# A change to a kernel

A Trainium2 kernel in Tile. Each change is traced through the code before it is run; then its result is given, and at the end why.

## The inputs

The reference program's inputs, by name, type and shape:

~~~text
x: float32 [16, 1024, 256]
adj: int32 [1024, 1024]
L0_gnn_mlp1_w: float32 [256, 512]
L0_gnn_mlp1_b: float32 [512]
L0_gnn_mlp2_w: float32 [512, 256]
L0_gnn_mlp2_b: float32 [256]
L0_gnn_W_fc: float32 [512, 512]
L0_gnn_a_fc: float32 [1024, 1]
L0_gnn_W_hand: float32 [256, 256]
L0_gnn_a_hand: float32 [512, 1]
L1_gnn_W: float32 [256, 256]
L1_gnn_a: float32 [512, 1]
~~~

## The kernel

This version passes the check below. Parts that the changes do not touch are left out, as marked.

~~~python
from contextlib import ExitStack
import concourse.bass as bass
import concourse.tile as tile
from concourse import mybir
from concourse._compat import with_exitstack
from concourse.masks import make_identity
F32 = mybir.dt.float32
BF16 = mybir.dt.bfloat16
I32 = mybir.dt.int32
U8 = mybir.dt.uint8
AF = mybir.ActivationFunctionType
OP = mybir.AluOpType
# ... lines 13 to 15 left out
HALF = 512
BIG = 1.0e30
EPS = 1e-5
SLOPE_A = 0.2
SLOPE_B = 0.01
from functools import partial
# ... lines 22 to 25 left out
def fast_path(ctx: ExitStack, tc: tile.TileContext, alarm, x, adj, w1, b1, w2, b2, w_fc, a_fc,
              w_hand, a_hand, w_l1, a_l1, out):
    nc = tc.nc
    NB, N, F = x.shape
    H = w1.shape[1]
    NT = N // P
    FC = F // P
    HC = H // P
    NH = N // HALF
    TH = HALF // P
    R = H + 2
    K = H + 1
    const = ctx.enter_context(tc.tile_pool(name="const", bufs=1))
    big = ctx.enter_context(tc.tile_pool(name="big", bufs=1))
    work = ctx.enter_context(tc.tile_pool(name="work", bufs=2))
    small = ctx.enter_context(tc.tile_pool(name="small", bufs=3))
    psum = ctx.enter_context(tc.tile_pool(name="psum", bufs=1, space=PSUM))
    dram = ctx.enter_context(tc.tile_pool(name="dram", bufs=1, space=bass.MemoryType.DRAM))
    def mm_psum(name):
        return psum.tile([P, HALF], F32, tag="mm", name=name, bufs=4)
    def tr_psum(name):
        return psum.tile([P, HALF], F32, tag="tr", name=name, bufs=2)
    def bc_psum(name):
        return psum.tile([P, NH * HALF], F32, tag="bc", name=name, bufs=1)
# ... lines 50 to 64 left out
    nc.gpsimd.affine_select(out=upto, in_=upto, pattern=[[1, P]], compare_op=OP.is_ge, fill=0.0,
                            base=0, channel_multiplier=-1)
    after = const.tile([P, P], F32, name="after")
    nc.vector.tensor_scalar(after, upto, -1.0, 1.0, op0=OP.mult, op1=OP.add)
    w1_sb = const.tile([P, FC, H], F32, name="w1_sb")
# ... lines 70 to 72 left out
    b2_sb = const.tile([P, FC], F32, name="b2_sb")
# ... lines 74 to 76 left out
    def attention_weight(src, vec, kc, fo, parts, name):
        per = fo // parts
        extra = 2 // parts
        lo = 0 if parts == 2 else extra
        t = const.tile([P, kc, parts, per + extra], F32, name=name)
        for g in range(parts):
            nc.sync.dma_start(
                t[:, :, g, lo:lo + per],
# ... lines 85 to 87 left out
        for s in range(2):
            col = t[:, :, s, per] if parts == 2 else t[:, :, 0, s]
            for c in range(kc):
                acc = small.tile([P, 2], F32, tag="wacc", name="wacc")
                for g in range(parts):
                    junk = work.tile([P, HALF], F32, tag="e1", name="wjunk")
                    nc.vector.scalar_tensor_tensor(
                        junk[:, :per], t[:, c, g, lo:lo + per], 1.0,
# ... lines 96 to 105 left out
    wh_sb = attention_weight(w_hand, a_hand, FC, F, 1, "wh_sb")
    wl_sb = attention_weight(w_l1, a_l1, FC, F, 1, "wl_sb")
    ones = const.tile([P, 1], F32, name="ones")
    nc.vector.memset(ones, 1.0)
    b2_less = const.tile([P, FC], F32, name="b2_less")
    for c in range(FC):
# ... lines 112 to 119 left out
    zero = work.tile([1, K], F32, tag="carry", name="zero", bufs=2)
# ... lines 121 to 128 left out
    def build_masks(t):
# ... lines 130 to 147 left out
    scatter_steps = []
    PAIR = 2 * P
    NQ = N // PAIR
    ATT = 8
    def at(lo, hi, steps):
        for i, step in enumerate(steps):
            table.append((lo + (hi - lo) * i / len(steps), len(table), step))
# ... lines 155 to 164 left out
    class Norm:
# ... lines 166 to 176 left out
        def root(self, h):
            r = self.rstd[:, h * TH:(h + 1) * TH]
            nc.gpsimd.tensor_scalar_add(r, self.mv[:, h * TH:(h + 1) * TH, 1], EPS)
            nc.gpsimd.tensor_tensor(r, r, power[:, :TH], OP.pow)
        def turn(self, t):
            h, u = divmod(t, TH)
            if self.hT is None:
                self.hT = big.tile([P, FC, N], F32, tag="hT", name=f"hT{self.name}", bufs=2)
            if u == 0:
                self.ps = [tr_psum(f"nt{self.name}_{h}_{c}") for c in range(FC)]
# ... lines 187 to 189 left out
            for c in range(FC):
                nc.tensor.transpose(self.ps[c][:, u * P:(u + 1) * P], hn[:, c * P:(c + 1) * P],
                                    ident)
            if u == TH - 1:
                for c in range(FC):
                    nc.scalar.activation(self.hT[:, c, h * HALF:(h + 1) * HALF], self.ps[c],
                                         AF.Relu)
        def stats_steps(self, h):
            return [partial(self.stats, t) for t in tiles(h)] + [partial(self.root, h)]
        def turn_steps(self, h):
            return [partial(self.turn, t) for t in tiles(h)]
    def half(h):
        return slice(h * TH, (h + 1) * TH)
    def tiles(h):
        return range(h * TH, (h + 1) * TH)
    class Masked:
# ... lines 206 to 210 left out
        def project(self, t):
# ... lines 212 to 217 left out
            for c in range(FC):
                nc.tensor.matmul(ps[:, :2 + F], lhsT=hT[:, c, t * P:(t + 1) * P],
                                 rhs=self.w_sb[:, c, 0, :], start=(c == 0), stop=(c == FC - 1))
            nc.scalar.copy(self.hm[:, t, :2 + F], ps[:, :2 + F])
        def extremes(self):
# ... lines 223 to 226 left out
        def vectors(self):
# ... lines 228 to 241 left out
            nc.scalar.activation(qwd[:, 0, :], g, AF.Exp, scale=slope - 1.0)
            nc.scalar.activation(qwd[:, 1, :], f2, AF.Exp, bias=top[:, 2:3], scale=1.0 - slope)
            nc.scalar.activation(qwd[:, 2, :], f2, AF.Exp, bias=top[:, 3:4], scale=slope)
            nc.vector.tensor_scalar_max(qwd[:, 1, :], qwd[:, 1, :], W_MIN)
            nc.vector.tensor_scalar_max(qwd[:, 2, :], qwd[:, 2, :], D_MIN)
        def row(self):
# ... lines 248 to 251 left out
        def scale(self, j):
            nc.scalar.activation(self.hm[:, j, 2:], self.hm[:, j, 2:], AF.Copy,
                                 scale=self.qwd[:, 2, j:j + 1])
# ... lines 255 to 261 left out
        def product(self, q, j):
# ... lines 263 to 268 left out
    class Gnn0(Masked):
        def finish(self, t, o_nat):
# ... lines 271 to 276 left out
            nc.scalar.activation(pos, ps[:, :F], AF.Relu, scale=rec)
# ... lines 278 to 285 left out
    class Gnn1(Masked):
        def finish(self, t, xt, b):
# ... lines 288 to 291 left out
            nc.scalar.activation(r, ps[:, :F], AF.Relu, scale=rec)
            nc.vector.tensor_add(xt[:, t, :], xt[:, t, :], r)
        def store(self, h, xt, b):
            nc.sync.dma_start(out[b, h * HALF:(h + 1) * HALF, :].rearrange("(t p) f -> p t f", p=P),
                              xt[:, h * TH:(h + 1) * TH, :])
    class Dense:
# ... lines 298 to 304 left out
        def mlp1(self, h, c, hT):
# ... lines 306 to 308 left out
            for kc in range(FC):
                nc.tensor.matmul(ps, lhsT=w1_sb[:, kc, c * P:(c + 1) * P],
                                 rhs=hT[:, kc, h * HALF:(h + 1) * HALF],
                                 start=(kc == 0), stop=(kc == FC - 1))
            nc.scalar.activation(self.resT[:, c, h * HALF:(h + 1) * HALF], ps, AF.Relu,
                                 bias=b1_sb[:, c:c + 1])
        def project(self, t, g):
# ... lines 316 to 327 left out
        def row(self):
# ... lines 329 to 343 left out
            self.ranks = small.tile([P, 3, NT], F32, tag="rank", name=f"rank_{b}")
            nc.gpsimd.memset(self.ranks[:, 0, :], 0.0)
            self.place = small.tile([P, NT], I32, tag="place", name=f"place_{b}")
        def rank(self, t):
            r2, rank = self.r2, self.ranks
            s = self.fs[:, 1, t:t + 1]
            junk = work.tile([P, N], U8, tag="junk", name=f"junk_{self.b}_{t}", bufs=1)
            if t:
                nc.vector.tensor_scalar(junk[:, :t * P], r2[:, :t * P], s, None, op0=OP.is_le,
                                        op1=OP.add, accum_out=rank[:, 0, t:t + 1])
            nc.vector.tensor_scalar(junk[:, t * P:], r2[:, t * P:], s, None, op0=OP.is_lt,
                                    op1=OP.add, accum_out=rank[:, 1, t:t + 1])
            nc.vector.scalar_tensor_tensor(junk[:, t * P:(t + 1) * P], r2[:, t * P:(t + 1) * P], s,
                                           after, op0=OP.is_equal, op1=OP.mult,
                                           accum_out=rank[:, 2, t:t + 1])
            nc.vector.scalar_tensor_tensor(self.place[:, t:t + 1], rank[:, 0, t:t + 1],
                                           rank[:, 1, t:t + 1], rank[:, 2, t:t + 1], op0=OP.add,
                                           op1=OP.add)
        def scatter(self, t):
# ... lines 363 to 366 left out
            if self.b >= 2:
                for reader in dense[self.b - 2].readers:
                    wait_for(made, reader, "the buffer is read")
            for other in self.writers:
                tc.declare_no_dep(made.ins, other.ins, query=mybir.DependencyQuery.ANY_SYNC,
                                  reason="distinct rows")
            self.writers.append(made)
        def query(self):
# ... lines 375 to 377 left out
            nc.scalar.activation(self.q, self.q, AF.Exp, scale=SLOPE_A - 1.0)
            self.signs = small.tile([P, NT], F32, tag="signs", name=f"signs_{self.b}")
        def sign(self, t):
# ... lines 381 to 384 left out
        def count(self):
# ... lines 386 to 388 left out
        def read_sorted(self):
            self.xs = big.tile([P, NT, R], F32, tag="seq", name=f"xs_{self.b}", bufs=2)
            rows = sorted_d[self.b % 2].rearrange("(p r) f -> p r f", p=P)
            for h in range(2):
                reader = nc.sync.dma_start(self.xs[:, half(h)], rows[:, half(h)])
# ... lines 394 to 396 left out
        def sums_begin(self):
# ... lines 398 to 402 left out
        def sums_weights(self, h):
            f2 = self.xs[:, half(h), K]
            nc.scalar.activation(self.bd[:, 1, half(h)], f2, AF.Exp, bias=self.top[:, 2:3],
                                 scale=SLOPE_A)
            nc.scalar.activation(self.bd[:, 0, half(h)], f2, AF.Exp, bias=self.top[:, 1:2],
                                 scale=1.0)
        def sum_before(self, r):
            xs, bd, tt = self.xs, self.bd, self.tt
            if r == 0:
                nc.vector.tensor_scalar(tt[:, 1, :], xs[:, 0, :K], bd[:, 1, 0:1], None, op0=OP.mult)
            else:
                nc.vector.scalar_tensor_tensor(tt[:, r + 1, :] if r + 1 < NT else self.all_t,
                                               xs[:, r, :K], bd[:, 1, r:r + 1], tt[:, r, :],
                                               op0=OP.mult, op1=OP.add)
        def write_before(self):
            nc.sync.dma_start(fine_d[self.b % 2][:N, :K].rearrange("(p r) f -> p r f", p=P),
                              self.tt)
        def sum_behind(self, r):
            xs, bd = self.xs, self.bd
            if r == NT - 1:
                nc.vector.tensor_scalar(xs[:, r, :K], xs[:, r, :K], bd[:, 0, r:r + 1], None,
                                        op0=OP.mult)
            else:
                nc.vector.scalar_tensor_tensor(xs[:, r, :K], xs[:, r, :K], bd[:, 0, r:r + 1],
                                               xs[:, r + 1, :K], op0=OP.mult, op1=OP.add)
        def write_behind(self):
            nc.sync.dma_start(fine_d[self.b % 2][:N, K:].rearrange("(p r) f -> p r f", p=P),
                              self.xs[:, :, :K])
        def carry(self, s):
            lhsT, total = ((upto, self.all_t), (after, self.xs[:, 0, :]))[s]
            carry = work.tile([P, K], F32, tag="carry", name=f"carry_{self.b}_{s}", bufs=2)
            for lo, n in ((0, F + 1), (F + 1, F)):
                ps = mm_psum(f"carry_{self.b}_{s}_{lo}")
                nc.tensor.matmul(ps[:, :n], lhsT=lhsT, rhs=total[:, lo:lo + n], start=True,
                                 stop=True)
                nc.scalar.copy(carry[:, lo:lo + n], ps[:, :n])
            coarse = coarse_d[self.b % 2]
            nc.sync.dma_start(coarse[:P, K:] if s else coarse[1:P + 1, :K], carry)
        def gather(self, h, coarse, u):
            if h not in self.got:
                self.got[h] = big.tile([P, TH, 2 * K], F32, tag="seq", name=f"got_{self.b}_{h}",
                                       bufs=2)
            t = h * TH + u
            nc.gpsimd.indirect_dma_start(
                out=self.got[h][:, u, :], out_offset=None,
                in_=(coarse_d if coarse else fine_d)[self.b % 2][:, :],
                in_offset=bass.IndirectOffsetOnAxis(ap=self.k[:, coarse, t:t + 1], axis=0),
                **({"compute_op": OP.add} if coarse else {}))
        def share(self, h):
            got = self.got[h]
            qh = self.q[:, h * TH:(h + 1) * TH]
            self.den = den = small.tile([P, 2, TH], F32, tag="den", name=f"den_{self.b}_{h}")
            nc.vector.tensor_mul(den[:, 0, :], got[:, :, F], qh)
            nc.vector.tensor_add(den[:, 0, :], den[:, 0, :], got[:, :, K + F])
            nc.vector.reciprocal(den[:, 0, :], den[:, 0, :])
            nc.vector.tensor_mul(den[:, 1, :], den[:, 0, :], qh)
        def mean(self, h, u):
            got, den, name = self.got[h], self.den, f"{self.b}_{h}_{u}"
            part = work.tile([P, K], F32, tag="part", name=f"part_{name}")
            nc.scalar.activation(part, got[:, u, :K], AF.Copy, scale=den[:, 1, u:u + 1])
            hp = self.hps[h, u] = work.tile([P, K], F32, tag="hp", name=f"hp_{name}", bufs=TH)
            nc.vector.scalar_tensor_tensor(hp, got[:, u, K:], den[:, 0, u:u + 1], part,
                                           op0=OP.mult, op1=OP.add)
        def merge(self, h, c):
            ps = tr_psum(f"hpT_{self.b}_{h}_{c}")
            lo = c * P + (c >= HC // 2)
            for u in range(TH):
                nc.tensor.transpose(ps[:, u * P:(u + 1) * P], self.hps[h, u][:, lo:lo + P], ident)
            e = work.tile([P, HALF], F32, tag="e2", name=f"e_{self.b}_{h}_{c}")
            nc.vector.tensor_scalar_min(e, ps, 0.0)
            nc.scalar.activation(e, e, AF.Exp)
            nc.scalar.activation(e, e, AF.Exp, bias=neg1)
            self.parts[h, c] = ps, e
        def merge_end(self, h, c):
            ps, e = self.parts.pop((h, c))
            dst = self.resT[:, c, h * HALF:(h + 1) * HALF]
            nc.vector.scalar_tensor_tensor(e, ps, 0.0, e, op0=OP.max, op1=OP.add)
            nc.gpsimd.tensor_add(dst, dst, e)
        def mlp2(self, h, c):
            if self.oT is None:
                self.oT = big.tile([P, FC, N], F32, tag="hT", name=f"oT_{self.b}", bufs=2)
            ps = mm_psum(f"m2_{self.b}_{h}_{c}")
            for kc in range(HC):
                nc.tensor.matmul(ps, lhsT=w2_sb[:, kc, c * P:(c + 1) * P],
                                 rhs=self.resT[:, kc, h * HALF:(h + 1) * HALF],
                                 start=(kc == 0), stop=(kc == HC - 1))
            nc.scalar.activation(self.oT[:, c, h * HALF:(h + 1) * HALF], ps, AF.Relu,
                                 bias=b2_less[:, c:c + 1])
        def natural(self, q):
            if self.o_nat is None:
                self.o_nat = big.tile([P, NT, F], F32, tag="onat", name=f"onat_{self.b}", bufs=1)
            ps = tr_psum(f"on_{self.b}_{q}")
            for u in range(2):
                for c in range(FC):
                    t = 2 * q + u
                    nc.tensor.transpose(ps[:, u * F + c * P:u * F + (c + 1) * P],
# ... lines 499 to 505 stand in the diff
    def load_first(b):
        xn[b] = load_x(b, "xn")
    def load_again(b):
        xs[b] = load_x(b, "x")
    for b in range(NB):
        dense[b] = Dense(b)
        norm1[b] = Norm(lambda b=b: xn[b], b, 0)
        norm2[b] = Norm(lambda b=b: xs[b], b, 1)
        gnn0[b] = Gnn0(lambda b=b: dense[b].oT, wh_sb, SLOPE_A, b, "a")
        gnn1[b] = Gnn1(lambda b=b: norm2[b].hT, wl_sb, SLOPE_B, b, "b")
    def each(f, *ranges):
        out = [()]
        for r in ranges:
            out = [o + (i,) for o in out for i in r]
# ... lines 520 to 623 stand in the diff
        masked_first(base, b)
        second_norm(base, b)
        masked_second(base + PERIOD, b)
        if b + 1 < NB:
            dense_begin(base, b + 1)
# ... lines 629 to 637 stand in the diff
    with tc.manual_schedule(engines={engine.PE, engine.DVE, engine.Activation, engine.SP}):
        for _, _, step in sorted(table, key=lambda entry: entry[:2]):
            traced = nc.cur_bb.bb.instructions
            n = len(traced)
            step()
            is_scatter = getattr(step, "func", None) in scatter_steps
            for ins in traced[n:]:
                if ins.engine != engine.Pool:
                    continue
                before = [] if last is None else [last]
                if is_scatter:
                    scatters.append(ins)
                else:
                    before, scatters, last = before + scatters, [], ins
                for other in before:
                    tc.add_manual_dep(ins, other.name,
                                      mybir.DependencyInfo(mybir.DependencyClass.NoSync,
                                                           mybir.DependencyReason.DATA),
                                      reason="order of GpSimd")
    nc.vector.tensor_scalar(trouble[:, 1:2], trouble[:, 1:2], SPREAD, None, op0=OP.is_gt)
    nc.vector.tensor_max(trouble[:, 0:1], trouble[:, 0:1], trouble[:, 1:2])
    all_ps = tr_psum("all_ps")
    row_broadcast(all_ps[:, :P], [trouble[:, 0:1]])
    nc.vector.tensor_reduce(trouble[:, 1:2], all_ps[:, :P], AX.X, OP.max)
    nc.vector.tensor_copy(alarm, trouble[0:1, 1:2])
@with_exitstack
def general_path(ctx: ExitStack, tc: tile.TileContext, x, adj, w1, b1, w2, b2, w_fc, a_fc,
                  w_hand, a_hand, w_l1, a_l1, out):
    nc = tc.nc
    NB, N, F = x.shape
    H = w1.shape[1]
    NT = N // P
    FC = F // P
    HC = H // P
    NH = N // HALF
    TH = HALF // P
    const = ctx.enter_context(tc.tile_pool(name="const", bufs=1))
    big = ctx.enter_context(tc.tile_pool(name="big", bufs=1))
    work = ctx.enter_context(tc.tile_pool(name="work", bufs=2))
    small = ctx.enter_context(tc.tile_pool(name="small", bufs=3))
    psum = ctx.enter_context(tc.tile_pool(name="psum", bufs=1, space=PSUM))
    def mm_psum(name):
        return psum.tile([P, HALF], F32, tag="mm", name=name, bufs=4)
    def tr_psum(name):
        return psum.tile([P, HALF], F32, tag="tr", name=name, bufs=2)
    def bc_psum(name):
        return psum.tile([P, NH, HALF], F32, tag="bc", name=name, bufs=1)
    def load_x(b):
        xt = big.tile([P, NT, F], F32, tag="x", name=f"x_{b}", bufs=2)
        nc.sync.dma_start(xt, x[b].rearrange("(t p) f -> p t f", p=P))
        return xt
    x_next = load_x(0)
    ident = const.tile([P, P], F32, name="ident")
    make_identity(nc, ident)
    ident16 = const.tile([P, P], BF16, name="ident16")
    nc.vector.tensor_copy(ident16, ident)
    ones = const.tile([P, 1], F32, name="ones")
    nc.vector.memset(ones, 1.0)
    power = const.tile([P, NT], F32, name="power")
    nc.vector.memset(power, -0.5)
    neg1 = const.tile([P, 1], F32, name="neg1")
    nc.vector.memset(neg1, -1.0)
    w1_sb = const.tile([P, FC, H], F32, name="w1_sb")
    nc.sync.dma_start(w1_sb, w1.rearrange("(c p) h -> p c h", p=P))
    b1_sb = const.tile([P, HC], F32, name="b1_sb")
    nc.sync.dma_start(b1_sb, b1.rearrange("(c p) -> p c", p=P))
    b2_sb = const.tile([P, FC], F32, name="b2_sb")
    nc.sync.dma_start(b2_sb, b2.rearrange("(c p) -> p c", p=P))
    def broadcast_rows(src, n):
        return bass.AP(tensor=src.tensor, offset=src.offset, ap=[[0, P], [1, n]])
    def attention_weight(src, vec, kc, fo, parts, first, name):
        per = fo // parts
        t = const.tile([P, kc, parts, per + first], F32, name=name)
        for g in range(parts):
            nc.sync.dma_start(
                t[:, :, g, first:],
                src[:, g * per:(g + 1) * per].rearrange("(c p) f -> p c f", p=P))
        a_bc = big.tile([P, 2, fo], F32, tag="hnat", name=name + "_a", bufs=1)
        nc.sync.dma_start(a_bc.rearrange("p s f -> p (s f)"), broadcast_rows(vec, 2 * fo))
        for s in range(2):
# ... lines 718 to 734 left out
    wh_sb = attention_weight(w_hand, a_hand, FC, F, 1, 2, "wh_sb")
    wl_sb = attention_weight(w_l1, a_l1, FC, F, 1, 2, "wl_sb")
# ... lines 737 to 739 left out
    def build_masks(t):
        for h in range(NH):
# ... lines 742 to 747 left out
            some = small.tile([P, 1], F32, tag="some", name="some")
# ... lines 749 to 758 left out
    def norm_transpose(xt, b, which):
# ... lines 760 to 767 left out
        hT = big.tile([P, FC, N], F32, tag="hT", name=f"hT{which}_{b}", bufs=2)
        for h in range(NH):
            ps = [tr_psum(f"nt{which}_{b}_{h}_{c}") for c in range(FC)]
            for u in range(TH):
                t = h * TH + u
# ... lines 773 to 775 left out
                for c in range(FC):
                    nc.tensor.transpose(ps[c][:, u * P:(u + 1) * P], hn[:, c * P:(c + 1) * P], ident)
            for c in range(FC):
# ... lines 779 to 786 left out
    def dense_attention(h_nat, b, resT):
# ... lines 788 to 796 left out
        nc.scalar.activation(bd[:, 0, :], f2, AF.Exp, bias=top[:, 1:2], scale=1.0)
        nc.scalar.activation(bd[:, 1, :], f2, AF.Exp, bias=top[:, 2:3], scale=SLOPE_A)
# ... lines 799 to 806 left out
        for h in range(NH):
            rows_ps = bc_psum(f"rows_{b}_{h}")
            row_broadcast(rows_ps[:, 0, :], cols(ac[:, 0, :], h * TH, TH))
            row_broadcast(rows_ps[:, 1, :], cols(ac[:, 1, :], h * TH, TH))
# ... lines 811 to 814 left out
            for j in range(NT):
                w = work.tile([P, HALF], F32, tag="w", name=f"wd_{b}_{h}_{j}")
                nc.scalar.activation(w, rows[:, 1, :], AF.Copy, scale=bd[:, 1, j:j + 1])
# ... lines 818 to 826 left out
            def products(c):
                accs[c] = mm_psum(f"acc_{b}_{h}_{c}")
                lo = 1 + (c % 2) * P
                for j in range(NT):
                    nc.tensor.matmul(accs[c], lhsT=h_nat[:, j, c // 2, lo:lo + P], rhs=att[j],
# ... lines 832 to 834 left out
            for u in range(TH):
                nc.tensor.matmul(sums[:, u:u + 1], lhsT=part[:, u * P:(u + 1) * P], rhs=ones,
                                 start=True, stop=True)
            rec = small.tile([P, TH], F32, tag="rec", name=f"rec_{b}_{h}")
            nc.vector.reciprocal(rec, sums[:, :TH])
# ... lines 840 to 855 left out
    def project(hT, w_sb, kc, name):
# ... lines 857 to 865 left out
    def masked_attention(hm, k, slope, name, finish):
# ... lines 867 to 890 left out
        for h in range(NH):
            rows_ps = bc_psum(f"rowsps_{name}_{h}")
            row_broadcast(rows_ps[:, 0, :], cols(uv[:, 0, :], h * TH, TH))
            row_broadcast(rows_ps[:, 1, :], cols(uv[:, 1, :], h * TH, TH))
# ... lines 895 to 907 left out
            for u in range(TH):
# ... lines 909 to 912 left out
                finish(h * TH + u, ps)
    def mlp1(hT, b):
        resT = big.tile([P, HC, N], F32, tag="resT", name=f"resT_{b}", bufs=1)
        for h in range(NH):
            for c in range(HC):
                ps = mm_psum(f"m1_{b}_{h}_{c}")
                for kc in range(FC):
                    nc.tensor.matmul(ps, lhsT=w1_sb[:, kc, c * P:(c + 1) * P],
                                     rhs=hT[:, kc, h * HALF:(h + 1) * HALF],
                                     start=(kc == 0), stop=(kc == FC - 1))
# ... lines 923 to 927 left out
    def project_fc(resT, h_nat, b, tiles):
        for t in tiles:
# ... lines 930 to 935 left out
    def mlp2(resT, b):
        oT = big.tile([P, FC, N], F32, tag="hT", name=f"oT_{b}", bufs=2)
        for h in range(NH):
            for c in range(FC):
# ... lines 940 to 946 left out
        hm = project(oT, wh_sb, FC, f"hm0_{b}")
        o_nat = big.tile([P, NT, F], F32, tag="onat", name=f"onat_{b}", bufs=1)
        for q in range(NT // 2):
            ps = tr_psum(f"on_{b}_{q}")
            for u in range(2):
                for c in range(FC):
# ... lines 953 to 958 left out
    def finish_gnn0(xt, o_nat, b):
        def finish(t, ps):
# ... lines 961 to 965 left out
            nc.scalar.activation(pos, ps[:, :F], AF.Relu, scale=rec)
# ... lines 967 to 972 left out
    def finish_gnn1(xt, b):
        def finish(t, ps):
# ... lines 975 to 977 left out
            nc.scalar.activation(r, ps[:, :F], AF.Relu, scale=rec)
            nc.gpsimd.tensor_add(xt[:, t, :], xt[:, t, :], r)
            if t % TH == TH - 1:
                t0 = t - TH + 1
# ... lines 982 to 987 left out
    for b in range(NB):
# ... lines 989 to 992 left out
        if b == 0:
            for t in range(NT):
                build_masks(t)
        hm, o_nat = mlp2(resT, b)
# ... lines 997 to 1002 left out
        hm = project(norm_transpose(xt, b, 1), wl_sb, FC, f"hm1_{b}")
# ... lines 1004 to 1032 left out
~~~

## The check

Each version is built for the chip and then run in the instruction-level simulator with its race detector on. The run must end, and the outputs must be finite and agree with the reference within bounds. A version can fail by a data race, a semaphore race, a deadlock, NaN or inf, wrong values, a read of memory that it has not written, or a refusal by the build. The simulator fills memory that was never written with NaN and refuses most reads of bytes that still belong to an earlier tile. Tile gives a tile its slot at its first write; tiles of one tag take their slots in the order in which the code first writes them, while other ready work may be reordered; a deadlock over slots is found when the kernel is built.

## Change 1, to the kernel above

~~~diff
--- before.py
+++ after.py
@@ -499,7 +499,7 @@
                                         self.oT[:, c, t * P:(t + 1) * P], ident)
             nc.scalar.activation(self.o_nat[:, 2 * q:2 * q + 2, :],
                                  ps.rearrange("p (u f) -> p u f", u=2), AF.Identity, bias=neg1)
-    PERIOD = 134.5
+    PERIOD = 136.0
     xn = {0: x_first}
     xs = {}
     norm1, norm2, dense, gnn0, gnn1 = {}, {}, {}, {}, {}
@@ -520,104 +520,110 @@
         return [partial(f, *o) for o in out]
     def first_norm(t0, b):
         n = norm1[b]
-        at(t0 - 26, t0 - 22, n.stats_steps(0))
-        at(t0 - 22, t0 - 18, n.stats_steps(1))
-        at(t0 - 9.5, t0 - 9.2, n.turn_steps(0))
-        at(t0 - 1.5, t0 - 0.5, n.turn_steps(1))
+        at(t0 - 30, t0 - 26, n.stats_steps(0))
+        at(t0 - 26, t0 - 22, n.stats_steps(1))
+        at(t0 - 6.5, t0 - 6.2, n.turn_steps(0))
+        at(t0 - 2.5, t0 - 2.2, n.turn_steps(1))
     def first_mlp(lo, hi, b):
         d = dense[b]
         at(lo, hi, [lambda h=h, c=c: d.mlp1(h, c, norm1[b].hT)
                     for h in range(NH) for c in range(HC)])
+    def dense_rows(spans, b):
+        steps = [partial(dense[b].project, t, 1) for t in range(NT)]
+        for lo, hi, n in spans:
+            at(lo, hi, steps[:n])
+            steps = steps[n:]
     def dense_begin(t0, b):
         d = dense[b]
-        at(t0 + 0, t0 + 14.4, [partial(d.project, t, 1) for t in range(NT)])
-        at(t0 + 14.6, t0 + 14.6, [d.row])
-        at(t0 + 15, t0 + 30, [partial(d.project, t, 0) for t in range(NT)])
-        at(t0 + 16.5, t0 + 32, each(d.rank, range(NT)))
+        at(t0 - 2, t0 - 2, [d.row])
+        at(t0 + 0, t0 + 15, [partial(d.project, t, 0) for t in range(NT)])
+        at(t0 + 0.5, t0 + 17, each(d.rank, range(NT)))
         scatter_steps.append(d.scatter)
-        at(t0 + 18, t0 + 33.5, each(scatter_steps[-1], range(NT)))
-        at(t0 + 33, t0 + 33, [d.query])
-        at(t0 + 36, t0 + 36, [d.read_sorted])
+        at(t0 + 2.1, t0 + 18.1, each(scatter_steps[-1], range(NT)))
+        at(t0 + 18, t0 + 18, [d.query])
+        at(t0 + 19, t0 + 19, [d.read_sorted])
     def dense_sums(t0, b):
         d = dense[b]
-        at(t0 + 33.6, t0 + 40, each(d.sign, range(TH)))
-        at(t0 + 36, t0 + 36, [d.sums_begin])
+        at(t0 + 20, t0 + 34, each(d.sign, range(NT)))
+        at(t0 + 19, t0 + 19, [d.sums_begin])
         for h in range(2):
-            at(t0 + 42 + 4 * h, t0 + 42 + 4 * h, [partial(d.sums_weights, h)])
-            at(t0 + 43 + 4 * h, t0 + 47 + 4 * h, each(d.sum_before, tiles(h)))
-        at(t0 + 51, t0 + 51, [d.write_before])
-        at(t0 + 51, t0 + 60, each(d.sum_behind, range(NT - 1, -1, -1)))
-        at(t0 + 60, t0 + 60, [d.write_behind])
-        at(t0 + 47, t0 + 60, each(d.sign, range(TH, NT)))
-        at(t0 + 65, t0 + 65, [d.count])
-        at(t0 + 68, t0 + 68, each(d.carry, range(2)))
+            at(t0 + 25 + 4 * h, t0 + 25 + 4 * h, [partial(d.sums_weights, h)])
+            at(t0 + 26 + 4 * h, t0 + 30 + 4 * h, each(d.sum_before, tiles(h)))
+        at(t0 + 34, t0 + 34, [d.write_before])
+        at(t0 + 34, t0 + 44, each(d.sum_behind, range(NT - 1, -1, -1)))
+        at(t0 + 44, t0 + 44, [d.write_behind])
+        at(t0 + 47, t0 + 47, [d.count])
+        at(t0 + 55, t0 + 55, each(d.carry, range(2)))
     def dense_end(t0, b):
         d, m = dense[b], gnn0[b]
         for h in range(NH):
-            at(t0 + 72 + 4 * h, t0 + 76 + 4 * h, each(d.gather, [h], [0], range(TH)))
-            at(t0 + 84 + 7 * h, t0 + 91 + 7 * h, each(d.gather, [h], [1], range(TH)))
-            lo = t0 + 96.5 + 9.2 * h
+            at(t0 + 58 + 4 * h, t0 + 62 + 4 * h, each(d.gather, [h], [0], range(TH)))
+            at(t0 + 70 + 7 * h, t0 + 77 + 7 * h, each(d.gather, [h], [1], range(TH)))
+            lo = t0 + 84 + 9.2 * h
             at(lo, lo, [partial(d.share, h)])
             at(lo + 0.1, lo + 3, each(d.mean, [h], range(TH)))
             at(lo + 3, lo + 11, each(d.merge, [h], range(HC)))
             at(lo + 5.5, lo + 13.5, each(d.merge_end, [h], range(HC)))
-        at(t0 + 111, t0 + 121.5, each(d.mlp2, range(NH), range(FC))[:3])
-        at(t0 + 121.5, t0 + 125, each(m.project, tiles(0)))
-        at(t0 + 125, t0 + 125, [partial(d.mlp2, NH - 1, FC - 1)])
-        at(t0 + 130, t0 + 133.5, each(m.project, tiles(1)))
-        at(t0 + 133.7, t0 + 133.7, [m.extremes])
+        at(t0 + 104, t0 + 114.5, each(d.mlp2, range(NH), range(FC))[:3])
+        at(t0 + 118, t0 + 121.5, each(m.project, tiles(0)))
+        at(t0 + 121.5, t0 + 121.5, [partial(d.mlp2, NH - 1, FC - 1)])
+        at(t0 + 130.5, t0 + 134, each(m.project, tiles(1)))
+        at(t0 + 135, t0 + 135, [m.extremes])
     def weights(m, q, lo, hi):
         at(lo, hi, each(m.weight, [q], range(NT)))
     def masked_first(t0, b):
         m, n = gnn0[b], norm2[b]
-        at(t0 + 1, t0 + 1, [m.vectors])
+        at(t0 + 1.9, t0 + 1.9, [m.vectors])
         at(t0 + 6, t0 + 6, [m.row])
         at(t0 + 6.5, t0 + 12, each(m.scale, range(NT)))
-        weights(m, 0, t0 + 7, t0 + 12)
-        at(t0 + 8, t0 + 8, [partial(load_again, b)])
-        at(t0 + 17, t0 + 29, each(dense[b].natural, range(NT // 2)))
-        at(t0 + 30, t0 + 58, each(m.product, range(NQ), range(NT)))
+        weights(m, 0, t0 + 8, t0 + 13)
+        at(t0 + 3, t0 + 3, [partial(load_again, b)])
+        at(t0 + 4, t0 + 15, each(dense[b].natural, range(NT // 2)))
+        at(t0 + 17, t0 + 45, each(m.product, range(NQ), range(NT)))
         for q in range(1, NQ):
-            weights(m, q, t0 + 33.2 if q == 1 else t0 + 24 + 7 * q, t0 + 31 + 7 * q)
+            weights(m, q, t0 + 11.5 + 7 * q, t0 + 18 + 7 * q)
         for t in range(NT):
-            lo = t0 + 37.2 + 7 * (t // 2) + 0.6 * (t % 2)
+            lo = t0 + 24.2 + 7 * (t // 2) + 0.6 * (t % 2)
             at(lo, lo, [lambda t=t: m.finish(t, dense[b].o_nat)])
             at(lo + 3.6, lo + 3.6, [lambda t=t: m.update(t, xs[b])])
             at(lo + 7, lo + 7, [partial(n.stats, t)])
         for h in range(NH):
-            at(t0 + 53 + 15 * h, t0 + 53 + 15 * h, [partial(n.root, h)])
+            at(t0 + 40 + 15 * h, t0 + 40 + 15 * h, [partial(n.root, h)])
     def second_norm(t0, b):
         n, m = norm2[b], gnn1[b]
-        at(t0 + 74.2, t0 + 74.3, n.turn_steps(0))
-        at(t0 + 86.2, t0 + 86.3, n.turn_steps(1))
-        at(t0 + 86.5, t0 + 93.5, each(m.project, range(NT)))
-        at(t0 + 94.5, t0 + 94.5, [m.extremes])
-        at(t0 + 96, t0 + 96, [m.vectors])
-        at(t0 + 100, t0 + 110, each(m.scale, range(NT)))
+        at(t0 + 61.2, t0 + 61.3, n.turn_steps(0))
+        at(t0 + 73.2, t0 + 73.3, n.turn_steps(1))
+        at(t0 + 73.5, t0 + 80.5, each(m.project, range(NT)))
+        at(t0 + 81.5, t0 + 81.5, [m.extremes])
+        at(t0 + 83, t0 + 83, [m.vectors])
+        at(t0 + 108, t0 + 130, each(m.scale, range(NT)))
     def masked_second(t0, b):
         m = gnn1[b]
-        at(t0 + 51.5, t0 + 51.5, [m.row])
-        at(t0 + 58, t0 + 86, each(m.product, range(NQ), range(NT)))
+        at(t0 + 38.5, t0 + 38.5, [m.row])
+        at(t0 + 45, t0 + 73, each(m.product, range(NQ), range(NT)))
         for q in range(NQ):
-            weights(m, q, t0 + 52.5 + 7 * q, t0 + 57.9 + 7 * q)
+            weights(m, q, t0 + 39.5 + 7 * q, t0 + 44.9 + 7 * q)
         for t in range(NT):
-            lo = t0 + 65.2 + 7 * (t // 2) + 0.6 * (t % 2)
+            lo = t0 + 52.2 + 7 * (t // 2) + 0.6 * (t % 2)
             at(lo, lo, [lambda t=t: m.finish(t, xs[b], b)])
         for h in range(NH):
-            at(t0 + 74 + 14 * h, t0 + 74 + 14 * h, [lambda h=h: m.store(h, xs[b], b)])
+            at(t0 + 61 + 14 * h, t0 + 61 + 14 * h, [lambda h=h: m.store(h, xs[b], b)])
     base = -1 * PERIOD
-    first_norm(base, 0)
-    first_mlp(base - 0.4, base - 0.4, 0)
+    first_norm(base - 18, 0)
+    first_mlp(base - 20, base - 20, 0)
+    dense_rows([(base - 19, base - 5, NT)], 0)
     dense_begin(base, 0)
-    at(base + 5, base + 5, [partial(load_first, 1)])
-    first_norm(base + 62, 1)
-    first_mlp(base + 62, base + 72, 1)
-    at(base + 0.2, base + 15, each(build_masks, range(TH)))
-    at(base + 34.5, base + 40, each(build_masks, range(TH, TH + 2)))
-    at(base + 62.2, base + 66, each(build_masks, range(TH + 2, NT)))
+    at(base - 15, base - 15, [partial(load_first, 1)])
+    first_norm(base + 48, 1)
+    first_mlp(base + 48, base + 62, 1)
+    at(base - 14.8, base - 0.5, each(build_masks, range(TH)))
+    at(base + 19.5, base + 25, each(build_masks, range(TH, TH + 2)))
+    at(base + 48.2, base + 52, each(build_masks, range(TH + 2, NT)))
     dense_sums(base, 0)
     dense_end(base, 0)
-    at(base + 70, base + 70, [partial(load_first, 2)])
+    at(base + 50, base + 50, [partial(load_first, 2)])
+    dense_rows([(base + 96, base + 104, 4), (base + 114.6, base + 118, 2),
+                (base + 125, base + 128, 2)], 1)
     first_norm(base + PERIOD, 2)
     for b in range(NB):
         base = b * PERIOD
@@ -629,9 +635,11 @@
             dense_sums(base, b + 1)
             dense_end(base, b + 1)
         if b + 2 < NB:
-            first_mlp(base + 94, base + 108, b + 2)
+            first_mlp(base + 81.6, base + 96, b + 2)
+            dense_rows([(base + 96.1, base + 103.5, 4), (base + 114.6, base + 118, 2),
+                        (base + 125, base + 128, 2)], b + 2)
         if b + 3 < NB:
-            at(base + 88.5, base + 88.5, [partial(load_first, b + 3)])
+            at(base + 75.5, base + 75.5, [partial(load_first, b + 3)])
             first_norm(base + PERIOD, b + 3)
     scatters, last = [], None
     engine = mybir.EngineType
~~~

### Trace

**Step 1. Hunks in order.**
- `PERIOD` goes from 134.5 to 136.0. Only sort keys in `table` change.
- `first_norm`: stats at t0-30..-22, turns at t0-6.5 and t0-2.5. Touches tags `hT` (2) and `tr` (2), and `xn`.
- New `dense_rows(spans, b)`: takes `project(t, 1)` out of `dense_begin` and places it earlier.
- `dense_begin`: `row` at -2, `project(t,0)` 0..15, rank, scatter, query, read about 15 to 17 earlier. Touches `r2`, `ranks`, `place`, `sorted_d`, `seq`.
- `dense_sums`, `dense_end`: earlier. Touches `seq`, `tr`, `mm`, `fine_d`, `coarse_d`.
- `masked_first`, `second_norm`, `masked_second`: mostly 13 earlier. Touches `mm`, `onat`, `hT`, weights.
- Prologue and loop: new placements of loads, mlp1, masks and rows.
No shape, operand, engine or tile call changes.

**Step 2. What can break.** PE, DVE, Activation and SP follow the order of `table`, and Pool instructions get edges in that order. Data edges come from the traced order. A failure can therefore come from a read traced before its write, an overwrite traced before the read of the old contents, or a slot wanted before its last reader in that order. Sizes: `[:3]` plus `(NH - 1, FC - 1)` of `mlp2` gives NH·FC = 4, and `carry` covers K = 2F+1, so FC = 2, HC = 4, TH = 4, NT = 8, NH = 2, NQ = 4.

**Step 3. Does `dense_rows` cover every tile once?** The prologue for batch 0 has one span of 8. Batch 1 has 4+2+2 = 8, and the loop's batch b+2 has 4+2+2 = 8. `partial` binds t, and `steps` is sliced in turn. Batches 0, 1 and 2 onward are all covered. The last row step is at 125 + 1.5 = 126.5, before `row` at 136-2 = 134. For batch 0, the last is base-19+12.25 = base-6.75, before base-2.

**Step 4. Is resT ready for the rows?** Batch 0: second turns at base-20.5..-20.275, mlp1 at base-20, rows from base-19. Batch 1: turns at base+41.5 and +45.5, mlp1 at 48..62, rows at 96. Loop: mlp1 at 81.6..96 (last 94.2), rows at 96.1. Every producer is traced first. Two resT lives overlap from 81.6 to 121.5. The old order also needed two (94 against 125), and the third comes at 217.6, after 121.5.

**Step 5. Rank and scatter.** `project(t,0)` is at 1.875t, `rank(t)` at 0.5+2.0625t, `scatter(t)` at 2.1+2t. t=0: 0, 0.5, 2.1. t=4: 7.5, 8.75, 10.1. t=7: 13.1, 14.9, 16.1. Each scatter follows its place and both halves of its row. `query` is at 18, after every projection. `read_sorted` at 19 follows the last scatter; `sums_begin` also has 19 but a later table index.

**Step 6. Could `r2` now clash with the masked rows?** `r2` now lives from -2, across `m.row` at +6, which it did not before (14.6 was after 6). The row body and `sign` are left out. If sign also reads `r2`, the old life (14.6 to about 58) already crossed gnn1's row at 51.5 and gnn0's weights until 51.1, so two lives were held then. New lives: `r2` -2..32.25, gnn0 rows 6..38.2, gnn1 rows 38.5..65.2: at most two. The printed lines show no overcommit, though the tag itself is unseen.

**Step 7. `hT`, two slots.** For period b: norm1[b+2] runs -6.5..94.2; norm2[b] runs 61.2..79.6; oT_{b+1} runs 104..150; norm1[b+3] starts at 129.5. At 61.2 the older oT_b was last read by `natural` at 12.25. At 104 both earlier ones are done. At 129.5 only oT is live. In the prologue, norm1[0] ends at base-20, norm1[1] at base+60.25, oT_0 starts at base+104 and norm1[2] at base+129.5. There is no third live tile.

**Step 8. `seq`, two slots.** `xs` is written at 19, and its last reads are write_behind (44) and carry (55). `got[0]` is first written at 58 and `got[1]` at 62. The last `mean` reads are 86.3 and 93.3+2.175 = 95.475. Should the row tile, whose allocation is left out, share this tag, its first write is at 96.1 (base+96 in the prologue), after 95.475, and its scatter ends at 16.1, before 19. It closes either way.

**Step 9. `tr`, two slots.** Turns hold two tiles over 129.5..129.73 and 133.5..133.73; gnn0 projects at 130.5..133.1 use `ps` outside those intervals, and `row` at 134 is after. Merges of h=0 are at 87, 89, 91, 93 with ends 89.5, 91.5, 93.5, 95.5: two held at most. h=1 starts at 96.2, after 95.5. `natural` at 4..12.25, norm2 turns at 61.2 and 73.2, and masks at 48.2 and 50.1 meet none of these.

**Step 10. `mm`, four slots.** Products run 17..45 and 45..73. Finishes come 0.2 and 0.8 after each pair. Carry at 55 lies 10 into the second stream, as 68 against 58 did; one pair holds two tiles and the four carry tiles pass through the others, each released by its copy. Slots come from a free pool, so no rotation forces a wait on the pair. Second projects start at 73.5; finish at 73.8 reads a completed product. mlp1 starts at 81.6.

**Step 11. Weights against products, with eight buffers (ATT) assumed.** gnn0 q=1: weight(1,j) = 18.5+0.8125j against product(0,j) = 17+0.875j; j=7: 24.19 against 23.13. Its own product is at 24+0.875j, 30.1 for j=7. Into gnn1: 39.5+0.675j against 38+0.875j; j=7: 44.225 against 44.125. It is tight, yet after.

**Step 12. `hp` and xs.** h=1 `mean` starts at 93.3; the last h=0 merge is 93.0. `load_again` at 3 needs the x tile of b-2, stored at about 75 in the preceding period. `load_first` at 75.5 follows turns ending at -2.3; in the prologue, load 1 at base-15 follows base-20.3 and load 2 at base+50 follows base+45.7. Norm2 stats end at 38.8 and 52.8, before roots at 40 and 55.

**Step 13. End of dense.** The last `merge_end` is 98.7+6 = 104.7, before `mlp2(1,0)` at 111. mlp2(0,·) at 104 needs h=0, finished at 95.5. Projects of tiles(0) at 118 follow both; mlp2(1,1) at 121.5 precedes projects at 130.5; `extremes` at 135 precedes `vectors` at 137.9. `gather` at 58 follows count (47), writes (34, 44) and carry (55).

**Step 14. Weighing.** Every read checked follows its write, and no tag shows more lives than slots. The riskiest new placement is the early `project(t,1)` with `row` at -2; `(base + 96.1, base + 103.5, 4)` after mean's 95.475 and `at(t0 - 2, t0 - 2, [d.row])` after 126.5 close it. Some tags in left-out lines could still produce a slot deadlock. The forecast is a pass.

Verdict before the run: it passes the check (chance of passing: 83 in 100).

### Result

The version passed the check. It also gave the right result on a Trainium2 chip.

## Why change 1 passed

A near version deadlocked:

~~~text
DeadlockException: Deadlock detected!
Tile carry_2_0_0_2861 (needed by I-2862, InstMatmult from kernel.py::436) is waiting for a slot of tag 'mm' of pool 'psum' (bufs=4); all of that tag's slots are held by ob_0_0_2791, ob_0_1_2793, ob_0_2_2856, ob_0_3_2858.
If the tiles on a line above must be live at the same time, raise bufs= for their tag or give some of them another tag.
  line 1037, in kernel: with tile.TileContext(nc) as tc:
~~~

From that version to this one:

~~~diff
--- before.py
+++ after.py
@@ -554,5 +554,5 @@
         at(t0 + 44, t0 + 44, [d.write_behind])
         at(t0 + 47, t0 + 47, [d.count])
-        at(t0 + 52, t0 + 52, each(d.carry, range(2)))
+        at(t0 + 55, t0 + 55, each(d.carry, range(2)))
     def dense_end(t0, b):
         d, m = dense[b], gnn0[b]
~~~

The easiest place to break is the `mm` tag (`bufs=4`) where `carry` falls among gnn1's products. By the code, `each(m.product, range(NQ), range(NT))` from `t0 + 45` to `t0 + 73` steps by 0.875, so pair 1 opens at 52. Pair 0 is read by `m.finish` only at 52.2 and 52.8. From 52 to 52.2 four accumulators are therefore held, and from 52.2 to 52.8 three.

In the near version, `at(t0 + 52, t0 + 52, each(d.carry, range(2)))` ties with `product(1, 0)`. `masked_second` enters the table before `dense_sums`, so the product comes first and the carry precedes both finishes. The message shows exactly that: `carry_2_0_0_2861`, needed by I-2862, waits while `ob_0_0_2791`, `ob_0_1_2793`, `ob_0_2_2856` and `ob_0_3_2858` hold all slots. The finishes that would free two of them come later in the `manual_schedule` order.

At `t0 + 55` both finishes are past and pair 2 opens only at 59. Two slots are free, and each of the four carry tiles is released by its own `nc.scalar.copy`. The slot limit comes from the code, and the message confirms that it binds.

The trace in hindsight. Step 10 reached the deciding place and its outcome holds, but it never named the 52 to 52.2 window in which all four slots are held. Step 14 ranked "the early `project(t,1)` with `row` at -2" as riskiest; the near version's run points to `carry`.

Step 6, "14.6 to about 58", is false: the old last `sign` step was 47 + 3·3.25 = 56.75. Step 7, "oT_{b+1} runs 104..150", is false: the last `natural` is at 136 + 12.25 = 148.25. Step 1, "`dense_sums`, `dense_end`: earlier", is too broad: in `dense_end` the projects of `tiles(1)` move from 130 to 130.5 and `m.extremes` from 133.7 to 135. None of these alters a conclusion.

Step 11 assumed eight weight buffers, step 8 guessed the row tile's tag, and step 6 rested on unseen users of `r2`. The pass settles that no slot deadlock arises in these tags, though not the guessed details.

To carry over. When steps that borrow a shared PSUM tag are moved in a manually ordered schedule, count the held slots at that exact key, ties included. Check whether a double-buffered accumulator pair has opened before the previous pair's last reader.
